# A change to a kernel

A Trainium2 kernel in raw Bass. Each change is traced through the code before it is run; then its result is given, and at the end why.

## The inputs

From the reference program:

~~~python
kernel_name = 'mk_flamingo_gated_d1_seqx_r2_f97a8c'
~~~

The reference program's inputs, by name, type and shape:

~~~text
x: float32 [2, 1024, 2048]
ctx_4096: float32 [2, 2048, 2048]
g_xattn: float32 [1]
g_ffn: float32 [1]
L0_xattn_x1_scale: float32 [1]
L0_xattn_x1_zp: float32 [1]
L0_xattn_x2_scale: float32 [1]
L0_xattn_x2_zp: float32 [1]
L0_ffn_kernel: bool [2048, 2048]
L0_ffn_scale: float32 []
~~~

## The kernel

This version passes the check below.

~~~python
from contextlib import ExitStack
import concourse.bass as bass
from concourse import mybir
def gated_quant_ffn_kernel(nc, x, ctx_in, g_attn, g_ffn, x1_scale, x1_zp, x2_scale, x2_zp, kw, kw_scale, out):
    F32, BF16, F16, F8, U8 = (mybir.dt.float32, mybir.dt.bfloat16, mybir.dt.float16,
                              mybir.dt.float8e4, mybir.dt.uint8)
    ALU, ACT = mybir.AluOpType, mybir.ActivationFunctionType
    AX = mybir.AxisListType
    B, S, D = x.shape
    K = ctx_in.shape[1]
    P = 128
    MT = S // P
    KT = K // P
    W = 512
    NC = D // W
    UK = W // P
    GK = 2
    NG = KT // GK
    EXC = round(D * 0.8)
    INH = -4.0
    EPS = 1e-5
    HS = 1024.0
    MAGIC = 1.5 * 2.0 ** 23
    QMAX = 255.0
    x_t = x.rearrange("b (m p) n -> b m p n", p=P)
    out_t = out.rearrange("b (m p) n -> b m p n", p=P)
    ctx_t = ctx_in.rearrange("b (t p) n -> b p t n", p=P)
    kw_t = kw.rearrange("(t p) n -> p t n", p=P)
    st = ExitStack()
    with st:
        def sb(name, shape, dt):
            return st.enter_context(nc.sbuf_tensor(name, shape, dt))
        def pb(name, shape, dt):
            return st.enter_context(nc.psum_tensor(name, shape, dt))
        def sem(name):
            return st.enter_context(nc.semaphore(name))
        X = sb("X", [P, MT, D], F32)
        A1T = sb("A1T", [P, KT, MT, P], BF16)
        A2 = sb("A2", [P, 2, KT, W], BF16)
        KW = sb("KW", [P, KT, D], F8)
        XT = sb("XT", [P, 2, NC, 2, UK, P], F16)
        stage = sb("stage", [P, 4, GK, W], F32)
        uf = sb("uf", [P, 2, W], F32)
        a1 = sb("a1", [P, 2, W], BF16)
        xn = sb("xn", [P, W], F32)
        hl = sb("hl", [P, 2, 2, W], F16)
        uw = XT[:, :, :, :, :, :].rearrange("p a c h t q -> p (a c h t q)").bitcast(F32)\
            .rearrange("p (a n) -> p a n", n=D)
        aw = [uf[:, :, :].rearrange("p a n -> p (a n)").bitcast(BF16),
              hl[:, :, :, :].rearrange("p a h n -> p (a h n)").bitcast(BF16)]
        acc = sb("acc", [P, GK, W], F16)
        sums = [acc[:, :, :],
                xn[:, :].bitcast(F16).rearrange("p (a n) -> p a n", a=GK)]
        ones = sb("ones", [P, P], F16)
        bn = sb("bn", [P, 2, NC, 6], F32)
        mv1 = sb("mv1", [P, 2, 2], F32)
        mv2 = sb("mv2", [P, 2, 2], F32)
        w1 = sb("w1", [P, 2, 4], F32)
        w2 = sb("w2", [P, 2, 4], F32)
        rs1 = sb("rs1", [P, 2, NC], F32)
        rsum = sb("rsum", [P, 1], F32)
        beta = sb("beta", [P, MT], F32)
        par = sb("par", [P, 32], F32)
        ksc = sb("ksc", [P, 1], F32)
        gate_t = sb("gate_t", [P, 1], F32)
        pcon = sb("pcon", [P, 4], F32)
        CONSTS = 6
        Y = [pb(f"Y{i}", [P, W], F32) for i in range(4)]
        corr = pb("corr", [P, NC, W], F32)
        kw_u8 = KW[:, :, :].bitcast(U8)
        KH = KT // 2
        far = KW[:, :, :].rearrange("p t n -> p (t n)").bitcast(F32)\
            .rearrange("p (s a n) -> p s a n", a=GK, n=W)
        NEAR, FAR = 4, 8
        def staged(g):
            return far[:, g - NEAR] if NEAR <= g < NEAR + FAR else stage[:, g % NEAR]
        (S1, S2, Z1, Z2, GA, GF, KS, R1, R2, C1, C2, D1, D2, N1, N2, TA, TF, AL, AD1, AD2, AK,
         AF) = range(22)
        def pc(i):
            return par[:, i:i + 1]
        scale_in = sem("scale_in")
        gain_in = sem("gain_in")
        x_first = [sem(f"x_first{m}") for m in range(MT)]
        x_next = [sem(f"x_next{i}") for i in range(2)]
        ctx_arrived = [sem(f"ctx_arrived{i}") for i in range(4)]
        far_arrived = [sem(f"far_arrived{i}") for i in range(FAR)]
        kw_in = [sem(f"kw_in{i}") for i in range(2)]
        out_stored = [sem(f"out_stored{i}") for i in range(2)]
        const_ready = sem("const_ready")
        const_step = sem("const_step")
        tanh_ready = sem("tanh_ready")
        par_step = sem("par_step")
        recip_ready = sem("recip_ready")
        center_ready = sem("center_ready")
        par_ready = sem("par_ready")
        kw_ready = sem("kw_ready")
        c_scaled = sem("c_scaled")
        c_rounded = sem("c_rounded")
        a2_ready = sem("a2_ready")
        first_sums = sem("first_sums")
        acc_ready = sem("acc_ready")
        acc_zeroed = sem("acc_zeroed")
        corr_raw = sem("corr_raw")
        corr_ready = sem("corr_ready")
        bn1_parts = sem("bn1_parts")
        var1_ready = sem("var1_ready")
        w1_ready = sem("w1_ready")
        u_scaled = sem("u_scaled")
        u_rounded = sem("u_rounded")
        a1_ready = sem("a1_ready")
        a1_turned = [sem(f"a1_turned{i}") for i in range(2)]
        rsum_ready = sem("rsum_ready")
        beta_ready = sem("beta_ready")
        bn2_parts = sem("bn2_parts")
        var2_ready = sem("var2_ready")
        w2_ready = sem("w2_ready")
        hi_ready = sem("hi_ready")
        xn_ready = sem("xn_ready")
        lo_ready = sem("lo_ready")
        xt_turned = [sem(f"xt_turned{i}") for i in range(2)]
        y_ready = sem("y_ready")
        pre_ready = sem("pre_ready")
        y_taken = sem("y_taken")
        pool_step = sem("pool_step")
        block = st.enter_context(nc.Block())
        half = MT // 2
        first_groups = [(0, 0), (0, 1), (1, 0), (0, 2), (1, 1), (1, 2), (0, 3), (1, 3), (0, 4), (0, 5), (0, 6),
                        (0, 7), (1, 4), (1, 5), (1, 6), (1, 7)]
        def g1(b, c, m):
            if b == 0 and c < 2:
                return first_groups.index((c, m))
            return b * 2 * MT * NC + c * MT + m
        def g2(b, m, q):
            return (2 * b + 1) * MT * NC + NC * m + q
        def a2_users_done(C):
            b, c = divmod(C, NC)
            return g1(b, c, MT - 1) + 1
        def units(L, q=0):
            return L if isinstance(L, int) and L < MT else L * NC + (q - MT * (NC - 1))
        def a1_turns(L, q=0):
            if isinstance(L, int) and L < MT:
                return 16 * (L // 2)
            return L * (8 * NC) + (16 * (q // 2) - 8 * NC * MT + 8 * MT)
        def xt_turns(b, T, q):
            return T * (8 * NC) + (8 * NC * MT * b + 16 * (q // 2))
        PRE_SPANS = [{2: (0, 3), 3: (3, 4)}, {1: (0, 2), 2: (2, 3), 3: (3, 4)}]
        PRES = [MT * len(spans) for spans in PRE_SPANS]
        LO, HI = 2, MT - 2
        def kw_factor(t):
            return 1.0 if (t + 1) * P <= EXC else INH if t * P >= EXC else ksc[:, :]
        def slots(eng, slot):
            for m in range(LO):
                slot(m, m)
            with eng.Fori(0, (HI - LO) // 2) as i:
                m = i * 2 + LO
                slot(m, LO)
                slot(m + 1, LO + 1)
            for m in range(HI, MT):
                slot(m, m)
        @block.sync
        def _(sp):
            def load_x(m):
                sp.dma_start(X[:, m, :], x_t[0, m]).then_inc(x_first[m], 16)
            def load_ctx(g, j=None):
                C, jj = divmod(g, NG)
                b, c = divmod(C, NC)
                if g >= NEAR + FAR:
                    sp.wait_ge(a2_ready, g - 3 if g >= 2 * NEAR + FAR else g - NEAR - FAR + 1)
                arrived = far_arrived[g - NEAR] if NEAR <= g < NEAR + FAR else ctx_arrived[g % NEAR]
                sp.dma_start(staged(g), ctx_t[b, :, jj * GK:(jj + 1) * GK, c * W:(c + 1) * W])\
                    .then_inc(arrived, 16)
            def load_kw(h):
                sp.wait_ge(a2_ready, NEAR + FAR)
                sp.dma_start(kw_u8[:, h * KH:(h + 1) * KH, :], kw_t[:, h * KH:(h + 1) * KH, :])\
                    .then_inc(kw_in[h], 16)
            def turn_tile(L):
                sp.wait_ge(a1_ready, units(L) + 1)
                sp.dma_start_transpose(A1T[:, :, L, :], aw[L % 2]).then_inc(a1_turned[L % 2], 16)
            def turn_a1(L, m, q):
                sp.wait_ge(a1_ready, units(L, q) + 1)
                sp.dma_start_transpose(A1T[:, q * UK:(q + 1) * UK, m, :], a1[:, q % 2])\
                    .then_inc(a1_turned[q % 2], 16)
            def turn_hl(b, T, q, p):
                if q == 0 and (not isinstance(T, int) or b or T >= 2):
                    sp.wait_ge(y_ready, T * NC + (g2(b, 0, 0) - NC) if not isinstance(T, int) or T >= 2
                               else g2(b - 1, MT - 2 + T, NC - 1) + 1)
                sp.wait_ge(lo_ready, T * NC + (b * MT * NC + q + 1))
                sp.dma_start_transpose(XT[:, p, q].rearrange("p h t c -> p (h t) c"),
                                       hl[:, q % 2].rearrange("p h n -> p (h n)"))\
                    .then_inc(xt_turned[q % 2], 16)
            load_x(0)
            sp.wait_ge(scale_in, 16 * 4)
            load_x(1)
            for i, t in ((GA, g_attn), (GF, g_ffn), (KS, kw_scale)):
                sp.dma_start(pc(i), t.rearrange("(a b) -> a b", a=1).broadcast_to([P, 1])).then_inc(gain_in, 16)
            for g in range(4, 8):
                load_ctx(g)
            turn_tile(0)
            load_ctx(8)
            load_ctx(9)
            load_x(2)
            load_ctx(10)
            load_ctx(11)
            turn_tile(1)
            load_ctx(12)
            load_ctx(13)
            load_x(3)
            load_ctx(14)
            load_ctx(15)
            load_x(4)
            turn_tile(2)
            load_x(5)
            turn_tile(3)
            load_x(6)
            turn_tile(4)
            load_x(7)
            for g in range(16, 20):
                load_ctx(g)
            turn_tile(5)
            load_kw(0)
            turn_tile(6)
            load_kw(1)
            turn_tile(7)
            for g in range(20, 4 * NG + 4):
                load_ctx(g)
            for q in range(NC):
                turn_hl(0, 0, q, 0)
            def store_out(b, m, par_):
                sp.wait_ge(y_taken, g2(b, m, NC - 1) + 1)
                sp.dma_start(out_t[b, m], X[:, m, :]).then_inc(out_stored[par_], 16)
            def stored(b, m, p):
                return 16 * (b * half) + 8 * (m - p + 2)
            def load_next(m, p):
                sp.wait_ge(out_stored[p], stored(0, m, p))
                sp.dma_start(X[:, m, :], x_t[1, m]).then_inc(x_next[p], 16)
            def turn_steps(b, m, s, q):
                if s < MT - 1:
                    if q == 0:
                        turn_hl(b, m + 1, 0, (s + 1) % 2)
                    if q < NC - 1:
                        turn_hl(b, m + 1, q + 1, (s + 1) % 2)
            def slot0(m, s):
                for q in range(NC):
                    turn_steps(0, m, s, q)
                    if s < LO:
                        load_ctx(4 * NG + NC * (s + 1) + q)
                    elif s < HI and q < 2:
                        load_ctx(5 * NG + NC + 2 * (s - LO) + q)
                    if s >= 1 and q == 0:
                        store_out(0, m - 1, (s - 1) % 2)
                    if s >= 1 and q == 1:
                        load_next(m - 1, (s - 1) % 2)
                    if s >= 2:
                        turn_a1(m + (MT - 2), m - 2, q)
            for m in range(MT):
                slot0(m, m)
            store_out(0, MT - 1, 1)
            turn_a1(2 * MT - 2, MT - 2, 0)
            turn_a1(2 * MT - 2, MT - 2, 1)
            load_next(MT - 1, 1)
            turn_a1(2 * MT - 2, MT - 2, 2)
            turn_a1(2 * MT - 2, MT - 2, 3)
            for q in range(NC):
                turn_a1(2 * MT - 1, MT - 1, q)
            for g in range(6 * NG + 4, 8 * NG):
                load_ctx(g)
            for q in range(NC):
                turn_hl(1, 0, q, 0)
            def slot1(m, s):
                for q in range(NC):
                    turn_steps(1, m, s, q)
                    if s >= 1 and q == 0:
                        p = (s - 1) % 2
                        sp.wait_ge(out_stored[p], stored(1, m - 3, p))
                        store_out(1, m - 1, p)
            for m in range(MT):
                slot1(m, m)
            sp.wait_ge(out_stored[1], stored(1, MT - 3, 1))
            for q, cols in ((NC - 2, slice(0, D - W)), (NC - 1, slice(D - W, D))):
                sp.wait_ge(y_taken, g2(1, MT - 1, q) + 1)
                sp.dma_start(out_t[1, MT - 1, :, cols], X[:, MT - 1, cols]).then_inc(out_stored[1], 16)
            sp.wait_ge(out_stored[0], 16 * MT)
            sp.wait_ge(out_stored[1], 16 * (MT + 1))
        @block.gpsimd
        def _(pool):
            nc.gpsimd.memset(ones[:, :], 1.0).then_inc(const_ready, 1)
            for i, v in enumerate((EPS, -0.5, HS, -HS)):
                nc.gpsimd.memset(pcon[:, i:i + 1], v).then_inc(const_ready, 1)
            nc.gpsimd.memset(ksc[:, :], 1.0).then_inc(const_step, 1)
            pool.wait_ge(const_step, 1)
            nc.gpsimd.affine_select(out=ksc[:, :], in_=ksc[:, :], compare_op=ALU.is_ge, fill=INH,
                                    base=EXC % P - 1, pattern=[[0, 1]], channel_multiplier=-1)\
                .then_inc(const_ready, 1)
            pool.wait_ge(const_ready, CONSTS)
            pool.wait_ge(recip_ready, 1)
            gt = nc.gpsimd.tensor_tensor
            def rstd1(L, p):
                pool.wait_ge(var1_ready, L + 1)
                if not isinstance(L, int) or L:
                    pool.wait_ge(w1_ready, L)
                w = w1[:, p]
                gt(w[:, 0:1], mv1[:, p, 1:2], pcon[:, 0:1], ALU.add).then_inc(pool_step, 1)
                yield
                gt(w[:, 1:2], w[:, 0:1], pcon[:, 1:2], ALU.pow).then_inc(pool_step, 1)
                yield
                if not isinstance(L, int) or L >= 2:
                    pool.wait_ge(u_scaled, units(L - 2, 3 if not isinstance(L, int) or L >= MT + 2 else 0) + 1)
                gt(w[:, 2:3], w[:, 1:2], pc(R1), ALU.mult).then_inc(pool_step, 1)
                yield
                gt(w[:, 0:1], w[:, 2:3], mv1[:, p, 0:1], ALU.mult).then_inc(pool_step, 1)
                yield
                gt(w[:, 3:4], pc(Z1), w[:, 0:1], ALU.subtract).then_inc(w1_ready, 1)
            def rstd2(T, p):
                pool.wait_ge(var2_ready, T + 1)
                if not isinstance(T, int) or T:
                    pool.wait_ge(w2_ready, T)
                w = w2[:, p]
                gt(w[:, 0:1], mv2[:, p, 1:2], pcon[:, 0:1], ALU.add).then_inc(pool_step, 1)
                yield
                gt(w[:, 1:2], w[:, 0:1], pcon[:, 1:2], ALU.pow).then_inc(pool_step, 1)
                yield
                if not isinstance(T, int) or T >= 2:
                    pool.wait_ge(hi_ready, T * NC - NC)
                    pool.wait_ge(lo_ready, T * NC - NC)
                gt(w[:, 2:3], w[:, 1:2], pcon[:, 2:3], ALU.mult).then_inc(pool_step, 1)
                yield
                gt(w[:, 0:1], w[:, 1:2], pcon[:, 3:4], ALU.mult).then_inc(pool_step, 1)
                yield
                gt(w[:, 3:4], w[:, 0:1], mv2[:, p, 0:1], ALU.mult).then_inc(w2_ready, 1)
            def run(base, gen, n0):
                k = n0
                for _ in gen:
                    k += 1
                    pool.wait_ge(pool_step, base + k)
            def summed(*js):
                for c, j in js:
                    if j == 1:
                        if c >= 2:
                            pool.wait_ge(corr_raw, c - 1)
                    else:
                        pool.wait_ge(first_sums, c * (NG - 1) + j - 1)
                    pool.wait_ge(a2_ready, c * NG + j + 1)
                    left = sums[c % 2] if j > 1 else A2[:, c % 2, 0:GK, :]
                    gt(sums[c % 2], left, A2[:, c % 2, j * GK:(j + 1) * GK, :], ALU.add).then_inc(first_sums, 1)
            todo = [(c, j) for c in range(NC) for j in range(1, NG)]
            run(0, rstd1(0, 0), 0)
            for L in range(1, MT):
                summed(*todo[2 * L - 2:2 * L])
                run(4 * L, rstd1(L, L % 2), 0)
            summed(*todo[2 * MT - 2:])
            for T in range(2):
                run(4 * (MT + T), rstd2(T, T), 0)
            at = 4 * (MT + 2)
            def slot0(m, s):
                base = m * 8 + (at if s == 0 else at - 4 - 4 * (s - HI if s > HI else 0))
                if s < HI:
                    run(base, rstd2(m + 2, s % 2), 0)
                if s >= 1:
                    run(base, rstd1(m + (MT - 1), (s - 1) % 2), 4 if s < HI else 0)
            slots(nc.gpsimd, slot0)
            at += 4 * (HI + MT - 1)
            run(at, rstd1(2 * MT - 1, 1), 0)
            at += 4
            for T in range(2):
                run(at + 4 * T, rstd2(MT + T, T), 0)
            at += 8
            with nc.gpsimd.Fori(0, HI // 2) as i:
                for p in range(2):
                    run(i * 8 + at, rstd2(i * 2 + (MT + 2 + p), p), 4 * p)
        @block.scalar
        def _(act):
            for i, t in ((S1, x1_scale), (S2, x2_scale), (Z1, x1_zp), (Z2, x2_zp)):
                act.dma_start(pc(i), t.rearrange("(a b) -> a b", a=1).broadcast_to([P, 1])).then_inc(scale_in, 16)
            for g in range(4):
                act.dma_start(stage[:, g], ctx_t[0, :, g * GK:(g + 1) * GK, 0:W]).then_inc(ctx_arrived[g], 16)
            act.wait_ge(scale_in, 16 * 4)
            act.wait_ge(recip_ready, 1)
            def ctx_scale(g, s):
                if isinstance(g, int) and NEAR <= g < NEAR + FAR:
                    act.wait_ge(far_arrived[g - NEAR], 16)
                    src = staged(g)
                else:
                    act.wait_ge(ctx_arrived[s], 16 if isinstance(g, int) and g < NEAR else (g - s) * 4 + (16 - 4 * FAR))
                    src = stage[:, s]
                nc.scalar.activation(src, src, ACT.Relu, bias=pc(Z2), scale=pc(R2)).then_inc(c_scaled, 1)
            def ctx_center(g, s, slot, j):
                act.wait_ge(c_rounded, g + 1)
                nc.scalar.activation(A2[:, slot, bass.ds(j * GK, GK), :], stage[:, s], ACT.Identity,
                                     bias=pc(N2)).then_inc(a2_ready, 1)
            def a2_free(C):
                if C >= 2:
                    act.wait_ge(y_ready, a2_users_done(C - 2))
                    if C - 2 < NC:
                        act.wait_ge(first_sums, (NG - 1) * (C - 1))
                    else:
                        act.wait_ge(acc_ready, NG * (C - 1 - NC))
            def scale(*gs):
                for g in gs:
                    ctx_scale(g, g % 4)
            def center(*gs):
                for g in gs:
                    C, j = divmod(g, NG)
                    if j == 0:
                        a2_free(C)
                    ctx_center(g, g % 4, C % 2, j)
            def quantized(C):
                g = C * NG
                center(*range(g, g + 4))
                scale(*range(g + 4, g + 8))
                center(*range(g + 4, g + 8))
            def tile_scale(L):
                act.wait_ge(w1_ready, L + 1)
                if L >= 2:
                    act.wait_ge(a1_ready, L - 1)
                nc.scalar.activation(uw[:, L % 2], X[:, L, :], ACT.Relu, bias=w1[:, L % 2, 3:4],
                                     scale=w1[:, L % 2, 2:3]).then_inc(u_scaled, 1)
            def tile_center(L):
                act.wait_ge(u_rounded, L + 1)
                if L >= 2:
                    act.wait_ge(a1_turned[L % 2], a1_turns(L))
                    act.wait_ge(beta_ready, L - 1)
                nc.scalar.activation(aw[L % 2], uw[:, L % 2], ACT.Identity, bias=pc(N1),
                                     accum_out=rs1[:, L % 2, 0:1]).then_inc(a1_ready, 1)
            def u_scale(L, q, p, m):
                if q == 0:
                    act.wait_ge(w1_ready, L + 1)
                act.wait_ge(a1_ready, units(L, q) - 1 if q >= 2 or not isinstance(L, int) or L > MT else MT)
                nc.scalar.activation(uf[:, q % 2], X[:, m, q * W:(q + 1) * W], ACT.Relu,
                                     bias=w1[:, p, 3:4], scale=w1[:, p, 2:3]).then_inc(u_scaled, 1)
            def u_center(L, q, p):
                act.wait_ge(u_rounded, units(L, q) + 1)
                act.wait_ge(a1_turned[q % 2], a1_turns(L, q))
                if q == 0:
                    act.wait_ge(beta_ready, L - 1)
                nc.scalar.activation(a1[:, q % 2], uf[:, q % 2], ACT.Identity, bias=pc(N1),
                                     accum_out=rs1[:, p, q:q + 1]).then_inc(a1_ready, 1)
            def ln1_tile(L):
                m, p = L % MT, L % 2
                u_scale(L, 0, p, m)
                for q in range(1, NC):
                    u_scale(L, q, p, m)
                    u_center(L, q - 1, p)
                u_center(L, NC - 1, p)
            def hi(b, T, q, p):
                if q == 0:
                    act.wait_ge(w2_ready, T + (b * MT + 1))
                if not isinstance(T, int) or b or T or q >= 2:
                    act.wait_ge(xt_turned[q % 2], xt_turns(b, T, q))
                nc.scalar.activation(hl[:, q % 2, 0], X[:, T, q * W:(q + 1) * W], ACT.Identity,
                                     bias=w2[:, p, 3:4], scale=w2[:, p, 2:3]).then_inc(hi_ready, 1)
            def convert_kw(*tiles):
                for t in tiles:
                    act.wait_ge(kw_in[t // KH], 16)
                    nc.scalar.activation(KW[:, t, :], kw_u8[:, t, :], ACT.Copy, scale=kw_factor(t),
                                         saturate=False).then_inc(kw_ready, 1)
            scale(0, 1, 2, 3)
            tile_scale(0)
            scale(4)
            act.wait_ge(gain_in, 16 * 3)
            nc.scalar.activation(par[:, TA:TF + 1], par[:, GA:GF + 1], ACT.Tanh).then_inc(tanh_ready, 1)
            act.wait_ge(center_ready, 1)
            tile_center(0)
            scale(5, 6, 7)
            tile_scale(1)
            scale(8, 9)
            tile_center(1)
            scale(10, 11)
            tile_scale(2)
            scale(12, 13)
            tile_center(2)
            scale(14, 15)
            for L in range(3, MT):
                tile_scale(L)
                tile_center(L)
            scale(16, 17, 18, 19)
            scale(*range(20, 28))
            convert_kw(0, 1)
            quantized(3)
            convert_kw(*range(2, KT - 4))
            for q in range(NC):
                hi(0, 0, q, 0)
                convert_kw(KT - 4 + q)
            hi(0, 1, 0, 1)
            def split_steps(b, m, s, q):
                if q < NC - 1:
                    if s < MT - 1:
                        hi(b, m + 1, q + 1, (s + 1) % 2)
                elif s < MT - 2:
                    hi(b, m + 2, 0, s % 2)
            def slot0(m, s):
                for q in range(NC):
                    split_steps(0, m, s, q)
                    if s >= 2:
                        u_scale(m + (MT - 2), q, s % 2, m - 2)
                    if s < LO:
                        scale(4 * NG + NC * s + q)
                        center(4 * NG + NC * s + q)
                        if s == LO - 1 and q == NC - 1:
                            a2_free(NC + 1)
                    elif s < HI and q in (1, 2):
                        j = (m - LO) * 2 + (q - 1)
                        sg = (5 * NG + 2 * (s - LO) + q - 1) % 4
                        ctx_scale(j + 5 * NG, sg)
                        ctx_center(j + 5 * NG, sg, 1, j)
                    if s >= 2:
                        u_center(m + (MT - 2), q, s % 2)
            slots(nc.scalar, slot0)
            scale(*range(6 * NG, 6 * NG + 4))
            ln1_tile(2 * MT - 2)
            ln1_tile(2 * MT - 1)
            quantized(6)
            scale(*range(7 * NG, 7 * NG + 4))
            quantized(7)
            for q in range(NC):
                hi(1, 0, q, 0)
            hi(1, 1, 0, 1)
            def slot1(m, s):
                for q in range(NC):
                    split_steps(1, m, s, q)
            slots(nc.scalar, slot1)
        @block.tensor
        def _(pe):
            pe.wait_ge(const_ready, CONSTS)
            def product1(b, c, m):
                C, y, L = b * NC + c, g1(b, c, m), b * MT + m
                if m:
                    pe.wait_ge(a2_ready, NG * (C + 1))
                if b == 0:
                    pe.wait_ge(a1_turned[m % 2], a1_turns(m) + 16)
                else:
                    for q in (NC - 2, NC - 1):
                        pe.wait_ge(a1_turned[q % 2], a1_turns(L, q) + 16)
                if y >= 4:
                    pe.wait_ge(y_taken, y - 3)
                for t in range(KT):
                    if m == 0 and t % GK == 0:
                        pe.wait_ge(a2_ready, NG * C + t // GK + 1)
                    last = nc.tensor.matmul(Y[y % 4][:, :], A1T[:, t, m, :], A2[:, C % 2, t, :],
                                            start=(t == 0), stop=(t == KT - 1))
                last.then_inc(y_ready, 1)
            def column_sums(C):
                if C >= NC:
                    pe.wait_ge(pre_ready, PRES[0])
                    pe.wait_ge(acc_ready, NG * (C + 1 - NC))
                else:
                    pe.wait_ge(first_sums, (NG - 1) * (C + 1))
                for t in range(GK):
                    src = acc[:, t, :] if C >= NC else sums[C % 2][:, t]
                    last = nc.tensor.matmul(corr[:, C % NC, :], ones[:, :], src,
                                            start=(t == 0), stop=(t == GK - 1))
                last.then_inc(corr_raw, 1)
            def product2(b, m, q, p):
                for t in range(KT):
                    if isinstance(m, int) and m == 0 and q == 0 and t % UK == 0:
                        u = t // UK
                        pe.wait_ge(xt_turned[u % 2], xt_turns(b, m, u) + 16)
                    for h in range(2):
                        last = nc.tensor.matmul(Y[q % 4][:, :], XT[:, p, t // UK, h, t % UK, :],
                                                KW[:, t, q * W:(q + 1) * W],
                                                start=(t == 0 and h == 0), stop=(t == KT - 1 and h == 1))
                last.then_inc(y_ready, 1)
            for c, m in first_groups:
                product1(0, c, m)
                if (c, m) in ((1, half - 1), (1, half)):
                    column_sums(0 if m < half else 1)
            for b in range(B):
                for c in range(2 if b == 0 else 0, NC):
                    for m in range(MT):
                        product1(b, c, m)
                        if m == 0 and b * NC + c > NC:
                            column_sums(b * NC + c)
                        if m == 0 and b == 0:
                            column_sums(c)
                def slot(m, s):
                    for q in range(NC):
                        pe.wait_ge(y_taken, m * NC + (g2(b, 0, q) - 3))
                        if q == 0 and s == 0:
                            if b == 0:
                                pe.wait_ge(kw_ready, KT)
                        elif q == 0:
                            for i in (NC - 2, NC - 1):
                                pe.wait_ge(xt_turned[i % 2], xt_turns(b, m, i) + 16)
                        if not isinstance(m, int):
                            nc.tensor.matmul(corr[:, NC - 1, 0:1], ones[:, :], ones[:, 0:1], start=True, stop=True)
                        product2(b, m, q, s % 2)
                    if b == 0 and s == LO - 1:
                        column_sums(NC)
                slots(nc.tensor, slot)
        @block.vector
        def _(dve):
            n = [0]
            def step(ins):
                n[0] += 1
                ins.then_inc(par_step, 1)
                dve.wait_ge(par_step, n[0])
            ts, tt = nc.vector.tensor_scalar, nc.vector.tensor_tensor
            dve.wait_ge(scale_in, 16 * 4)
            nc.vector.reciprocal(par[:, R1:R2 + 1], par[:, S1:S2 + 1]).then_inc(recip_ready, 1)
            def centers():
                z, c, d, ng = (par[:, i:i + 2] for i in (Z1, C1, D1, N1))
                step(ts(c, z, 0.0, QMAX, ALU.max, ALU.min))
                step(ts(c, c, MAGIC, None, ALU.add))
                step(ts(ng, c, -1.0, None, ALU.mult))
                step(ts(c, c, -MAGIC, None, ALU.add))
                tt(d, c, z, ALU.subtract).then_inc(center_ready, 1)
            def gains():
                dve.wait_ge(center_ready, 1)
                dve.wait_ge(gain_in, 16 * 3)
                dve.wait_ge(tanh_ready, 1)
                step(ts(pc(AL), pc(TA), pc(S1), pc(S2), ALU.mult, ALU.mult))
                step(ts(par[:, AD1:AD2 + 1], par[:, D1:D2 + 1], pc(AL), None, ALU.mult))
                ts(pc(AK), pc(AD1), pc(D2), float(K), ALU.mult, ALU.mult).then_inc(par_ready, 1)
                ts(pc(AF), pc(TF), pc(KS), 1.0 / HS, ALU.mult, ALU.mult).then_inc(par_ready, 1)
                dve.wait_ge(par_ready, 2)
            def gate(t):
                nc.vector.memset(t, 0.0)
            def stats(src, k, mv, parts, count, var_ready):
                if not isinstance(count, int) or count > 1:
                    dve.wait_ge(var_ready, count - 1)
                gate(mv)
                for q in range(NC):
                    last = nc.vector.bn_stats(bn[:, k, q], src[:, q * W:(q + 1) * W])
                last.then_inc(parts, 1)
                dve.wait_ge(parts, count)
                gate(gate_t[:, :])
                nc.vector.bn_aggr(mv, bn[:, k]).then_inc(var_ready, 1)
            def stats1(L, m, p, first=None):
                if first is not None:
                    dve.wait_ge(x_first[first], 16)
                else:
                    dve.wait_ge(x_next[p], (m - p) * 8 + 16)
                if not isinstance(L, int) or L >= 2:
                    dve.wait_ge(w1_ready, L - 1)
                stats(X[:, m], 0, mv1[:, p], bn1_parts, L + 1, var1_ready)
            def stats2(b, T, p):
                if isinstance(T, int):
                    dve.wait_ge(y_taken, g1(b, NC - 1, T) + 1)
                if not isinstance(T, int) or b or T >= 2:
                    dve.wait_ge(w2_ready, T + (b * MT - 1))
                    dve.wait_ge(lo_ready, T * NC + (b * MT - 1) * NC)
                stats(X[:, T], 1, mv2[:, p], bn2_parts, T + (b * MT + 1), var2_ready)
            def u_round(L, q):
                dve.wait_ge(u_scaled, units(L, q) + 1)
                ts(uf[:, q % 2], uf[:, q % 2], QMAX, MAGIC, ALU.min, ALU.add).then_inc(u_rounded, 1)
            def row_beta(L, m, p):
                if isinstance(L, int) and L < MT:
                    dve.wait_ge(a1_ready, L + 1)
                    src = rs1[:, p, 0:1]
                else:
                    dve.wait_ge(a1_ready, units(L, NC - 1) + 1)
                    dve.wait_ge(beta_ready, L)
                    nc.vector.reduce_sum(rsum[:, :], rs1[:, p], axis=AX.X).then_inc(rsum_ready, 1)
                    dve.wait_ge(rsum_ready, L - (MT - 1))
                    src = rsum[:, :]
                ts(beta[:, bass.ds(m, 1)], src, pc(AD2), pc(AK), ALU.mult, ALU.add).then_inc(beta_ready, 1)
            def tile_round(L):
                dve.wait_ge(u_scaled, L + 1)
                ts(uw[:, L % 2], uw[:, L % 2], QMAX, MAGIC, ALU.min, ALU.add).then_inc(u_rounded, 1)
            def ctx_round(g, s):
                dve.wait_ge(c_scaled, g + 1)
                src = staged(g) if isinstance(g, int) else stage[:, s]
                ts(src, src, QMAX, MAGIC, ALU.min, ALU.add).then_inc(c_rounded, 1)
            def rounded(*gs):
                for g in gs:
                    ctx_round(g, g % 4)
            def centered(*gs):
                for g in gs:
                    C, j = divmod(g, NG)
                    if j == 0 and C == 2:
                        dve.wait_ge(y_ready, a2_users_done(0))
                        dve.wait_ge(first_sums, NG - 1)
                    dve.wait_ge(c_rounded, g + 1)
                    ts(A2[:, C % 2, j * GK:(j + 1) * GK, :], staged(g), pc(N2), None, ALU.add)\
                        .then_inc(a2_ready, 1)
            def acc_zero(C):
                dve.wait_ge(corr_raw, C)
                nc.vector.memset(acc[:, :, :], 0.0).then_inc(acc_zeroed, 1)
                dve.wait_ge(acc_zeroed, C + 1 - NC)
            def ctx_sum(g, slot, j):
                dve.wait_ge(a2_ready, g + 1)
                if not isinstance(g, int) or g > NC * NG:
                    dve.wait_ge(acc_ready, g - NC * NG)
                tt(acc[:, :, :], acc[:, :, :], A2[:, slot, bass.ds(j * GK, GK), :], ALU.add)\
                    .then_inc(acc_ready, 1)
            def summed(*gs):
                for g in gs:
                    ctx_sum(g, g // NG % 2, g % NG)
            def ctx_granule(g):
                C, j = divmod(g, NG)
                if j == 0:
                    acc_zero(C)
                ctx_round(g, g % 4)
                if j:
                    summed(g - 1)
                if j == NG - 1:
                    summed(g)
            def scale_corr(C):
                dve.wait_ge(corr_raw, C + 1)
                cc = corr[:, C % NC, :]
                ts(cc, cc, pc(AD1), None, ALU.mult).then_inc(corr_ready, 1)
            def pre(b, c, m):
                first, end = PRE_SPANS[b][c]
                dve.wait_ge(corr_ready, b * NC + end)
                dve.wait_ge(beta_ready, b * MT + m + 1)
                if first < c:
                    dve.wait_ge(y_taken, g1(b, c - 1, m) + 1)
                xs = X[:, m, first * W:end * W]
                cs = corr[:, first:end, :].rearrange("p c n -> p (c n)")
                nc.vector.scalar_tensor_tensor(xs, xs, beta[:, m:m + 1], cs, ALU.add, ALU.add)\
                    .then_inc(pre_ready, 1)
            def take1(b, c, m):
                y = g1(b, c, m)
                if c in PRE_SPANS[b]:
                    dve.wait_ge(pre_ready, b * PRES[0] + MT * sorted(PRE_SPANS[b]).index(c) + m + 1)
                dve.wait_ge(y_ready, y + 1)
                xs = X[:, m, c * W:(c + 1) * W]
                nc.vector.scalar_tensor_tensor(xs, Y[y % 4][:, :], pc(AL), xs, ALU.mult, ALU.add)\
                    .then_inc(y_taken, 1)
            def take2(b, m, q):
                dve.wait_ge(y_ready, m * NC + (g2(b, 0, q) + 1))
                xs = X[:, m, q * W:(q + 1) * W]
                nc.vector.scalar_tensor_tensor(xs, Y[q % 4][:, :], pc(AF), xs, ALU.mult, ALU.add)\
                    .then_inc(y_taken, 1)
            def lo(b, T, q, p):
                tu = T * NC + (b * MT * NC + q)
                if q == 0:
                    dve.wait_ge(w2_ready, T + (b * MT + 1))
                if not isinstance(T, int) or b or T or q:
                    dve.wait_ge(lo_ready, tu)
                ts(xn[:, :], X[:, T, q * W:(q + 1) * W], mv2[:, p, 0:1], w2[:, p, 2:3],
                   ALU.subtract, ALU.mult).then_inc(xn_ready, 1)
                dve.wait_ge(xn_ready, tu + 1)
                dve.wait_ge(hi_ready, tu + 1)
                tt(hl[:, q % 2, 1], xn[:, :], hl[:, q % 2, 0], ALU.subtract).then_inc(lo_ready, 1)
            def groups(b, c, ms, beside=lambda m: None):
                ms = list(ms)
                if c in PRE_SPANS[b]:
                    pre(b, c, ms[0])
                for m, after in zip(ms, ms[1:] + [None]):
                    beside(m)
                    if after is not None and c in PRE_SPANS[b]:
                        pre(b, c, after)
                    take1(b, c, m)
            def beside_chunk(C, sums, ahead):
                g = C * NG
                rounds = {2: [g + 4], 3: [g + 5, g + 6], 4: [g + 7]}
                if ahead:
                    rounds.update({6: [g + 8, g + 9], 7: [g + 10, g + 11]})
                adds = {1: [g, g + 1], 2: [g + 2], 3: [g + 3], 4: [g + 4], 5: [g + 5], 6: [g + 6], 7: [g + 7]}
                def beside(m):
                    if sums and m == 0:
                        acc_zero(C)
                    rounded(*rounds.get(m, ()))
                    if sums:
                        summed(*adds.get(m, ()))
                return beside
            def stats_of(L):
                stats1(L, L, L % 2, first=L)
            stats_of(0)
            centers()
            def both(*gs):
                for g in gs:
                    rounded(g)
                    centered(g)
            both(0, 1, 2, 3)
            tile_round(0)
            stats_of(1)
            both(4, 5, 6, 7)
            tile_round(1)
            both(8, 9)
            gains()
            for L in range(2):
                row_beta(L, L, L)
            stats_of(2)
            both(10, 11)
            tile_round(2)
            both(12, 13)
            stats_of(3)
            row_beta(2, 2, 0)
            both(14, 15)
            taken = {3: 2, 4: 2, 5: 2, 6: 1, 7: 1}
            done = 0
            for L in range(3, MT):
                tile_round(L)
                if L + 1 < MT:
                    stats_of(L + 1)
                row_beta(L, L, L % 2)
                for c, m in first_groups[done:done + taken[L]]:
                    take1(0, c, m)
                done += taken[L]
            rounded(16, 17, 18, 19)
            for c, m in first_groups[done:first_groups.index((1, half))]:
                take1(0, c, m)
            plan = {half: ([], [16, 17, 18, 19]), half + 1: ([20, 21],) * 2, half + 2: ([22, 23],) * 2,
                    half + 3: ([24, 25, 26, 27], [])}
            def third_chunk(m):
                rounded(*plan[m][0])
                centered(*plan[m][1])
            groups(0, 1, range(half, MT), third_chunk)
            for c in range(3):
                scale_corr(c)
            groups(0, 2, range(MT), beside_chunk(3, sums=False, ahead=False))
            def last_chunk(b):
                scale_corr(b * NC + NC - 1)
                def split(m):
                    if 0 < m <= 2:
                        stats2(b, m - 1, m - 1)
                    if m >= MT - NC:
                        lo(b, 0, m - (MT - NC), 0)
                groups(b, NC - 1, range(MT), split)
                lo(b, 1, 0, 1)
            last_chunk(0)
            def split_steps(b, m, s, q):
                if s < MT - 2 and q == 2:
                    stats2(b, m + 2, s % 2)
                if q < NC - 1:
                    if s < MT - 1:
                        lo(b, m + 1, q + 1, (s + 1) % 2)
                elif s < MT - 2:
                    lo(b, m + 2, 0, s % 2)
                if q:
                    take2(b, m, q - 1)
                elif s:
                    take2(b, m - 1, NC - 1)
            def slot0(m, s):
                for q in range(NC):
                    split_steps(0, m, s, q)
                    if s < LO:
                        ctx_granule(4 * NG + NC * s + q)
                    elif s < HI and q in (1, 2):
                        j = (m - LO) * 2 + (q - 1)
                        sg = (5 * NG + 2 * (s - LO) + q - 1) % 4
                        ctx_round(j + 5 * NG, sg)
                        ctx_sum(j + 5 * NG, 1, j)
                    if s >= 2:
                        u_round(m + (MT - 2), q)
                    if q == NC - 1 and s >= 1:
                        stats1(m + (MT - 1), m - 1, (s - 1) % 2)
                if s == LO - 1:
                    acc_zero(NC + 1)
                if s >= 2:
                    row_beta(m + (MT - 2), m - 2, s % 2)
            slots(nc.vector, slot0)
            take2(0, MT - 1, NC - 1)
            for q in range(NC):
                u_round(2 * MT - 2, q)
            row_beta(2 * MT - 2, MT - 2, 0)
            groups(1, 0, range(2))
            stats1(2 * MT - 1, MT - 1, 1)
            groups(1, 0, [2])
            for q in range(NC):
                u_round(2 * MT - 1, q)
            row_beta(2 * MT - 1, MT - 1, 1)
            groups(1, 0, range(3, MT), lambda m: rounded(6 * NG + m - NC) if m >= NC else None)
            scale_corr(NC)
            scale_corr(NC + 1)
            groups(1, 1, range(MT), beside_chunk(6, sums=True, ahead=True))
            scale_corr(NC + 2)
            groups(1, 2, range(MT), beside_chunk(7, sums=True, ahead=False))
            last_chunk(1)
            def slot1(m, s):
                for q in range(NC):
                    split_steps(1, m, s, q)
            slots(nc.vector, slot1)
            take2(1, MT - 1, NC - 1)
_INS = ["x", "ctx_4096", "g_xattn", "g_ffn", "L0_xattn_x1_scale", "L0_xattn_x1_zp", "L0_xattn_x2_scale",
        "L0_xattn_x2_zp", "L0_ffn_kernel", "L0_ffn_scale"]
def kernel(**inputs):
    import numpy as np
    import concourse.bacc as bacc
    from concourse.bass_utils import run_bass_kernel_spmd
    nc = bacc.Bacc("TRN2", target_bir_lowering=False, num_devices=1)
    arrays, args = {}, []
    for name in _INS:
        a = np.ascontiguousarray(inputs[name])
        if a.ndim == 0:
            a = a.reshape(1)
        arrays[f"in_{name}"] = a
        args.append(nc.dram_tensor(f"in_{name}", a.shape, mybir.dt.from_np(a.dtype), kind="ExternalInput").ap())
    shape = arrays["in_x"].shape
    out = nc.dram_tensor("out", shape, mybir.dt.float32, kind="ExternalOutput").ap()
    gated_quant_ffn_kernel(nc, *args, out)
    r = run_bass_kernel_spmd(nc, [arrays], core_ids=[0])
    return r.results[0]["out"]
~~~

## The check

Each version is built for the chip and then run in the instruction-level simulator with its race detector on. The run must end, and the outputs must be finite and agree with the reference within bounds. A version can fail by a data race, a semaphore race, a deadlock, NaN or inf, wrong values, a read of memory that it has not written, or a refusal by the build. The simulator fills memory that was never written with NaN and refuses most reads of bytes that still belong to an earlier tile.

## Change 1, to the kernel above

~~~diff
--- before.py
+++ after.py
@@ -72,8 +72,11 @@
         far = KW[:, :, :].rearrange("p t n -> p (t n)").bitcast(F32)\
             .rearrange("p (s a n) -> p s a n", a=GK, n=W)
         NEAR, FAR = 4, 8
+        ROUND = NEAR + FAR
+        def in_far(g):
+            return isinstance(g, int) and g < 2 * ROUND and g % ROUND >= NEAR
         def staged(g):
-            return far[:, g - NEAR] if NEAR <= g < NEAR + FAR else stage[:, g % NEAR]
+            return far[:, g % ROUND - NEAR] if in_far(g) else stage[:, g % NEAR]
         (S1, S2, Z1, Z2, GA, GF, KS, R1, R2, C1, C2, D1, D2, N1, N2, TA, TF, AL, AD1, AD2, AK,
          AF) = range(22)
         def pc(i):
@@ -96,6 +99,7 @@
         kw_ready = sem("kw_ready")
         c_scaled = sem("c_scaled")
         c_rounded = sem("c_rounded")
+        a2_first = sem("a2_first")
         a2_ready = sem("a2_ready")
         first_sums = sem("first_sums")
         acc_ready = sem("acc_ready")
@@ -137,6 +141,8 @@
             return g1(b, c, MT - 1) + 1
         def units(L, q=0):
             return L if isinstance(L, int) and L < MT else L * NC + (q - MT * (NC - 1))
+        def a2(n):
+            return (a2_first, n) if isinstance(n, int) and n <= 3 * NG else (a2_ready, n - 3 * NG)
         def a1_turns(L, q=0):
             if isinstance(L, int) and L < MT:
                 return 16 * (L // 2)
@@ -164,13 +170,13 @@
             def load_ctx(g, j=None):
                 C, jj = divmod(g, NG)
                 b, c = divmod(C, NC)
-                if g >= NEAR + FAR:
-                    sp.wait_ge(a2_ready, g - 3 if g >= 2 * NEAR + FAR else g - NEAR - FAR + 1)
-                arrived = far_arrived[g - NEAR] if NEAR <= g < NEAR + FAR else ctx_arrived[g % NEAR]
+                if g >= ROUND:
+                    sp.wait_ge(*a2(g - NEAR + 1 if g >= 2 * ROUND + NEAR else g - ROUND + 1))
+                arrived = far_arrived[g % ROUND - NEAR] if in_far(g) else ctx_arrived[g % NEAR]
                 sp.dma_start(staged(g), ctx_t[b, :, jj * GK:(jj + 1) * GK, c * W:(c + 1) * W])\
                     .then_inc(arrived, 16)
             def load_kw(h):
-                sp.wait_ge(a2_ready, NEAR + FAR)
+                sp.wait_ge(*a2(2 * ROUND))
                 sp.dma_start(kw_u8[:, h * KH:(h + 1) * KH, :], kw_t[:, h * KH:(h + 1) * KH, :])\
                     .then_inc(kw_in[h], 16)
             def turn_tile(L):
@@ -207,21 +213,27 @@
             load_x(3)
             load_ctx(14)
             load_ctx(15)
+            turn_tile(2)
             load_x(4)
-            turn_tile(2)
             load_x(5)
             turn_tile(3)
             load_x(6)
+            load_x(7)
             turn_tile(4)
-            load_x(7)
             for g in range(16, 20):
                 load_ctx(g)
             turn_tile(5)
+            for g in range(20, 24):
+                load_ctx(g)
+            turn_tile(6)
+            for g in range(24, 28):
+                load_ctx(g)
+            turn_tile(7)
             load_kw(0)
-            turn_tile(6)
+            for g in range(28, 32):
+                load_ctx(g)
             load_kw(1)
-            turn_tile(7)
-            for g in range(20, 4 * NG + 4):
+            for g in range(32, 36):
                 load_ctx(g)
             for q in range(NC):
                 turn_hl(0, 0, q, 0)
@@ -339,15 +351,17 @@
                             pool.wait_ge(corr_raw, c - 1)
                     else:
                         pool.wait_ge(first_sums, c * (NG - 1) + j - 1)
-                    pool.wait_ge(a2_ready, c * NG + j + 1)
+                    pool.wait_ge(*a2(c * NG + j + 1))
                     left = sums[c % 2] if j > 1 else A2[:, c % 2, 0:GK, :]
                     gt(sums[c % 2], left, A2[:, c % 2, j * GK:(j + 1) * GK, :], ALU.add).then_inc(first_sums, 1)
             todo = [(c, j) for c in range(NC) for j in range(1, NG)]
             run(0, rstd1(0, 0), 0)
+            ahead, done = (0, 2, 4, 3, 2, 0, 1, 1), 0
             for L in range(1, MT):
-                summed(*todo[2 * L - 2:2 * L])
+                summed(*todo[done:done + ahead[L]])
+                done += ahead[L]
                 run(4 * L, rstd1(L, L % 2), 0)
-            summed(*todo[2 * MT - 2:])
+            summed(*todo[done:])
             for T in range(2):
                 run(4 * (MT + T), rstd2(T, T), 0)
             at = 4 * (MT + 2)
@@ -376,11 +390,12 @@
             act.wait_ge(scale_in, 16 * 4)
             act.wait_ge(recip_ready, 1)
             def ctx_scale(g, s):
-                if isinstance(g, int) and NEAR <= g < NEAR + FAR:
-                    act.wait_ge(far_arrived[g - NEAR], 16)
+                if in_far(g):
+                    act.wait_ge(far_arrived[g % ROUND - NEAR], 16 * (g // ROUND + 1))
                     src = staged(g)
                 else:
-                    act.wait_ge(ctx_arrived[s], 16 if isinstance(g, int) and g < NEAR else (g - s) * 4 + (16 - 4 * FAR))
+                    act.wait_ge(ctx_arrived[s], 16 * (g // ROUND + 1) if isinstance(g, int) and g < 2 * ROUND
+                                else (g - s) * 4 + (16 - 4 * 2 * FAR))
                     src = stage[:, s]
                 nc.scalar.activation(src, src, ACT.Relu, bias=pc(Z2), scale=pc(R2)).then_inc(c_scaled, 1)
             def ctx_center(g, s, slot, j):
@@ -469,14 +484,18 @@
             scale(12, 13)
             tile_center(2)
             scale(14, 15)
-            for L in range(3, MT):
-                tile_scale(L)
+            tile_scale(3)
+            tile_center(3)
+            tile_scale(4)
+            for L in range(4, MT):
+                if L + 1 < MT:
+                    tile_scale(L + 1)
                 tile_center(L)
-            scale(16, 17, 18, 19)
-            scale(*range(20, 28))
-            convert_kw(0, 1)
+                if L > 4:
+                    scale(2 * L + 6, 2 * L + 7)
+            scale(*range(22, 28))
             quantized(3)
-            convert_kw(*range(2, KT - 4))
+            convert_kw(*range(0, KT - 4))
             for q in range(NC):
                 hi(0, 0, q, 0)
                 convert_kw(KT - 4 + q)
@@ -524,7 +543,7 @@
             def product1(b, c, m):
                 C, y, L = b * NC + c, g1(b, c, m), b * MT + m
                 if m:
-                    pe.wait_ge(a2_ready, NG * (C + 1))
+                    pe.wait_ge(*a2(NG * (C + 1)))
                 if b == 0:
                     pe.wait_ge(a1_turned[m % 2], a1_turns(m) + 16)
                 else:
@@ -534,7 +553,7 @@
                     pe.wait_ge(y_taken, y - 3)
                 for t in range(KT):
                     if m == 0 and t % GK == 0:
-                        pe.wait_ge(a2_ready, NG * C + t // GK + 1)
+                        pe.wait_ge(*a2(NG * C + t // GK + 1))
                     last = nc.tensor.matmul(Y[y % 4][:, :], A1T[:, t, m, :], A2[:, C % 2, t, :],
                                             start=(t == 0), stop=(t == KT - 1))
                 last.then_inc(y_ready, 1)
@@ -671,13 +690,13 @@
                         dve.wait_ge(first_sums, NG - 1)
                     dve.wait_ge(c_rounded, g + 1)
                     ts(A2[:, C % 2, j * GK:(j + 1) * GK, :], staged(g), pc(N2), None, ALU.add)\
-                        .then_inc(a2_ready, 1)
+                        .then_inc(a2_first, 1)
             def acc_zero(C):
                 dve.wait_ge(corr_raw, C)
                 nc.vector.memset(acc[:, :, :], 0.0).then_inc(acc_zeroed, 1)
                 dve.wait_ge(acc_zeroed, C + 1 - NC)
             def ctx_sum(g, slot, j):
-                dve.wait_ge(a2_ready, g + 1)
+                dve.wait_ge(*a2(g + 1))
                 if not isinstance(g, int) or g > NC * NG:
                     dve.wait_ge(acc_ready, g - NC * NG)
                 tt(acc[:, :, :], acc[:, :, :], A2[:, slot, bass.ds(j * GK, GK), :], ALU.add)\
@@ -778,24 +797,30 @@
             stats_of(3)
             row_beta(2, 2, 0)
             both(14, 15)
-            taken = {3: 2, 4: 2, 5: 2, 6: 1, 7: 1}
+            taken = {3: 2, 4: 2, 5: 2, 6: 2, 7: 1}
             done = 0
             for L in range(3, MT):
                 tile_round(L)
-                if L + 1 < MT:
-                    stats_of(L + 1)
+                if L == 3:
+                    stats_of(4)
+                if L + 2 < MT:
+                    stats_of(L + 2)
                 row_beta(L, L, L % 2)
                 for c, m in first_groups[done:done + taken[L]]:
                     take1(0, c, m)
                 done += taken[L]
-            rounded(16, 17, 18, 19)
-            for c, m in first_groups[done:first_groups.index((1, half))]:
+                if L > 5:
+                    rounded(2 * L + 4, 2 * L + 5)
+            left = first_groups[done:first_groups.index((1, half))]
+            for i, (c, m) in enumerate(left):
                 take1(0, c, m)
-            plan = {half: ([], [16, 17, 18, 19]), half + 1: ([20, 21],) * 2, half + 2: ([22, 23],) * 2,
-                    half + 3: ([24, 25, 26, 27], [])}
+                if i < 2:
+                    rounded(20 + 2 * i, 21 + 2 * i)
+            plan = {half: ([24, 25], [16, 17, 18, 19]), half + 1: ([26, 27], [20, 21, 22, 23])}
             def third_chunk(m):
-                rounded(*plan[m][0])
-                centered(*plan[m][1])
+                if m in plan:
+                    centered(*plan[m][1])
+                    rounded(*plan[m][0])
             groups(0, 1, range(half, MT), third_chunk)
             for c in range(3):
                 scale_corr(c)
~~~

### Trace

1. The hunks, in order (MT=8, NC=4, KT=16, NG=8, GK=2, P=128, W=512).
 - `ROUND`=12, `in_far`, `staged`: far slots take g 4..11 and 16..23; `stage` takes 0..3, 12..15 and 24 up.
 - New semaphore `a2_first`; helper `a2(n)` picks it for integer n<=24, else `a2_ready` at n-24.
 - SP: `load_ctx`, `load_kw` waits; order of x loads, tile transposes, ctx loads and kw loads.
 - Pool: `summed` wait; sums per tile set by `ahead`.
 - ACT: `ctx_scale` thresholds; tile loop pipelined by one; scales 16..21 inside it; `convert_kw(0, 1)` moved after `quantized(3)`.
 - PE: `product1` waits.
 - DVE: `centered` increments `a2_first`; `ctx_sum` wait; order of stats, takes, rounds and centers.

2. Does each count on the split semaphore name the right granule? `centered` runs on 0..15 (`both`) and 16..23 (`plan`): 24 increments, all DVE, in g order. ACT's `ctx_center` starts at g=24 (`quantized(3)`), so `a2_ready` n-24 fits. `product1` with C=2 asks `a2(17)`..`a2(24)`, all first; C=3 asks `a2_ready` 1..8. In the dynamic loop `ctx_sum(j + 5 * NG, ...)` has a non-integer g, taking `a2_ready`, g+1-24. Every old waiter (`load_ctx`, `load_kw`, `summed`, `product1`, `ctx_sum`) goes through `a2`. The split is needed, since ACT may centre 24 while DVE centres 20..23; two separate counters keep the counts unambiguous.

3. Are staging slots overwritten early? For 12<=g<28 the wait is `a2(g-11)`, the centring of g-12: load 12 waits 1 (granule 0, stage[0]); load 16 waits 5 (granule 4, far 0); load 23 waits 12 (granule 11, far 7); load 24 waits 13 (granule 12, stage[0]). From 28 it is `a2(g-3)`: load 28 waits `a2_ready` 1, granule 24. Each is the last reader of that slot.

4. Arrival counts. Far: `16 * (g // ROUND + 1)` gives 16 for 4..11 and 32 for 16..23. Stage: 16 for 0..3, 32 for 12..15; g=24 gives 24*4+16-64=48, g=28 gives 64, g=40 gives 112, the seventh load of slot 0 (0,12,24,28,32,36,40). A second load on one semaphore is issued only after the earlier granule was centred, which follows ACT's wait on the first through `c_scaled`. The Trainium skill's DMA page warns that two DMAs in flight sharing a semaphore can satisfy a wait early; here they are never in flight together.

5. KW aliases far: KW is 16*2048 = 32768 bytes a partition, far 8*2*512*4 = 32768. `load_kw` waits `a2(24)`, so granule 23, the last in far, has been read. Scaling and rounding of each slot precede its centring. `convert_kw` still waits `kw_in`.

6. ACT's tile pipeline. Order: scale 3, centre 3, scale 4, then scale 5, centre 4, scale 6, centre 5, scale 7, centre 6, centre 7. `tile_scale(5)` waits `a1_ready` 4, so centre 3 has left `uw[:, 1]`; `tile_scale(6)` waits 5, centre 4. No wait names a later instruction on ACT. `tile_center` still waits the transpose of L-2 and `beta_ready` L-1 before rewriting `aw` and `rs1`.

7. Statistics are a tile further ahead. stats 5 rewrites `mv1[:, 1]`: `stats1` waits `w1_ready` 4, so rstd1(3) has read it. `bn[:, 0]` is protected by `var1_ready` 5 before stats 5. rstd1(5) replaces the `w1` scale after `u_scaled` 4, i.e. `tile_scale(3)`. Closed for 6 (`w1_ready` 5) and 7 (6) likewise.

8. Could Pool's larger `ahead` hold back rstd1 and close a cycle? L=1 sums need `a2_first` 3, from `both(0, 1, 2, 3)`, before `tile_round(1)`. L=2 takes (0,3)..(0,6), needing 7; DVE has centred 7 before `tile_round(2)`. L=3 takes (0,7),(1,1),(1,2), needing 11; `both(10, 11)` precedes `tile_round(3)`. L=4 needs 13, L=6 14, L=7 15; all 16 are centred before the loop at L=3. The remainder starts at (1,7), needing 16. Sums total 2+4+3+2+0+1+1=13, no gap; `run(4 * L, ...)` bases depend only on rstd steps.

9. Could the DVE loop starve? L=3: stats 4 and 5 need x loads that SP issues after `turn_tile(2)`, i.e. `a1_ready` 3, whose `tile_round(2)` is past. row_beta(3) needs centre 3. L=4: row_beta(4) needs centre 4, behind `tile_scale(5)`, behind rstd1(5), behind stats 5, issued at L=3. That is why stats moved ahead. stats 6 needs x 6, loaded after `turn_tile(3)`, ready. L=5: centre 5 sits behind scale 6 and stats 6 (L=4). L=6: centre 6 sits behind scales 16,17, whose loads follow `turn_tile(4)`, and scale 7, stats 7 (L=5). L=7: scales 18,19 were loaded before `turn_tile(5)`. Each link is earlier.

10. Takes: 2+2+2+2+1=9 groups, leaving (0,5),(0,6),(0,7). At L=6 they are (0,3),(1,3), both tile 3 and below; at L=7 (0,4). PE's `column_sums(0)` after (1,3) needs `first_sums` 7, satisfied by Pool's L=3. PE's `y_taken` lag of 3 is met in the same order of `first_groups`.

11. Rounds 16..27. The DVE sequence 16,17 / 18,19 / 20..23 / 24,25 / 26,27 is ascending; ACT's scales 16..21 then 22..27 are ascending too. Loads 20..27 follow `turn_tile(5)` and `turn_tile(6)`, waiting at most `a2_first` 16. Nothing needs the centring of 16 before scale 27, since 24..27 use `stage`, freed by 12..15. `centered(16)` waits `y_ready` 12 and `first_sums` 7, so A2 slot 0 is free.

12. SP's new tail: `load_kw(0)` waits 24, then load 28 waits `a2_ready` 1. Does ACT stall behind it? `quantized(3)` centres 24..27 first, needing `c_rounded` 25..28 and the release of slot 1 (`y_ready` 16, `first_sums` 14); all come from DVE's `third_chunk`, Pool and PE without scale 28. Then scale 28 follows load 28. DVE reaches 24 centred at m=5, before asking `rounded(28)` in the chunk-2 groups. `load_kw(1)` after load 31 waits nothing newer; `convert_kw` follows `quantized(3)` on ACT, and load 35 waits `a2_ready` 8, already past by then. No cycle.

13. Operands: no new instruction type, no new tile, one more semaphore; slices keep their shapes. The removed early `convert_kw(0, 1)` was a producer only for `kw_ready`, which PE awaits at 16.

14. No fault stands. The riskiest access is the second ctx round in far followed by the kw load over it; `sp.wait_ge(*a2(2 * ROUND))` closes it, and the ordering of stats ahead of tile scales closes the pipelining. The forecast is a pass, with residual risk in a missed queue-order cycle.

Verdict before the run: it passes the check (chance of passing: 93 in 100).

### Result

The version passed the check.

## Why change 1 passed

A near version failed with a semaphore race:

~~~text
SemaphoreRace: Activation (I-1094) increments semaphore 138:a2_ready from 24 to 25 and is not ordered after SP (I-121)'s wait for it >= 24, which can be met by DVE (I-5138) (incremented it to 21), DVE (I-5140) (incremented it to 22), DVE (I-5142) (incremented it to 23), DVE (I-5144) (incremented it to 24) and also by DVE (I-5138) (incremented it to 21), DVE (I-5140) (incremented it to 22), DVE (I-5142) (incremented it to 23) and this update: on hardware the wait may pass after either.
~~~

From that version to this one (the hunks that bear on the fault; 3 others are left out):

~~~diff
--- before.py
+++ after.py
@@ -100,4 +100,5 @@
         c_scaled = sem("c_scaled")
         c_rounded = sem("c_rounded")
+        a2_first = sem("a2_first")
         a2_ready = sem("a2_ready")
         first_sums = sem("first_sums")
@@ -141,4 +142,6 @@
         def units(L, q=0):
             return L if isinstance(L, int) and L < MT else L * NC + (q - MT * (NC - 1))
+        def a2(n):
+            return (a2_first, n) if isinstance(n, int) and n <= 3 * NG else (a2_ready, n - 3 * NG)
         def a1_turns(L, q=0):
             if isinstance(L, int) and L < MT:
@@ -169,10 +172,10 @@
                 b, c = divmod(C, NC)
                 if g >= ROUND:
-                    sp.wait_ge(a2_ready, g - NEAR + 1 if g >= 2 * ROUND + NEAR else g - ROUND + 1)
+                    sp.wait_ge(*a2(g - NEAR + 1 if g >= 2 * ROUND + NEAR else g - ROUND + 1))
                 arrived = far_arrived[g % ROUND - NEAR] if in_far(g) else ctx_arrived[g % NEAR]
                 sp.dma_start(staged(g), ctx_t[b, :, jj * GK:(jj + 1) * GK, c * W:(c + 1) * W])\
                     .then_inc(arrived, 16)
             def load_kw(h):
-                sp.wait_ge(a2_ready, 2 * ROUND)
+                sp.wait_ge(*a2(2 * ROUND))
                 sp.dma_start(kw_u8[:, h * KH:(h + 1) * KH, :], kw_t[:, h * KH:(h + 1) * KH, :])\
                     .then_inc(kw_in[h], 16)
@@ -551,5 +554,5 @@
                 for t in range(KT):
                     if m == 0 and t % GK == 0:
-                        pe.wait_ge(a2_ready, NG * C + t // GK + 1)
+                        pe.wait_ge(*a2(NG * C + t // GK + 1))
                     last = nc.tensor.matmul(Y[y % 4][:, :], A1T[:, t, m, :], A2[:, C % 2, t, :],
                                             start=(t == 0), stop=(t == KT - 1))
@@ -688,5 +691,5 @@
                     dve.wait_ge(c_rounded, g + 1)
                     ts(A2[:, C % 2, j * GK:(j + 1) * GK, :], staged(g), pc(N2), None, ALU.add)\
-                        .then_inc(a2_ready, 1)
+                        .then_inc(a2_first, 1)
             def acc_zero(C):
                 dve.wait_ge(corr_raw, C)
~~~

The weak point is the hand-over of centring from DVE to ACT at granule 24. In `third_chunk`, `plan[half]` rounds 24 and 25 after centring 16 to 19, and 20 to 23 are centred only at `half + 1`. ACT's `ctx_center` for 24 waits `c_rounded` 25 and `a2_free(3)` (`y_ready` 16, `first_sums` 14), none of which needs centring 20 to 23.

With one counter, ACT's increment could stand in for a DVE one. The near run reports exactly this: SP's wait for 24 can be met by DVE's four increments to 21, 22, 23 and 24, or by the first three plus ACT's. Only `load_kw` asks 24 on SP, so I-121 is likely its first half and I-1094 likely the centring of 24. The rule is that an increment which a wait does not count, and which could stand in for one that it counts, must be ordered after that wait or after the increments that it counts; by the message, ACT's is not ordered after the wait, and it can also take the place of DVE's fourth.

Here `centered` ends in `.then_inc(a2_first, 1)`, and `a2(n)` sends integer counts up to `3 * NG` = 24 to it. `a2_first` is incremented by DVE alone, in order; `a2_ready` by ACT alone. The per-granule wait in `product1` moves too: with one counter, PE could have read granules of chunk 2 before they were written.

On a chip. No chip run of this version is shown, and a pass in the simulator leaves that open.

The trace in hindsight. The forecast was right. Step 2 decided it: ACT may centre 24 while DVE centres 20 to 23, so two counters are needed. That matches the near run's message; step 14 named the same `load_kw` wait. Recounted: `a2(24)` for `load_kw`, loads 24 to 27 waiting 13 to 16, stage threshold 112 at g=40, 13 Pool sums and nine takes all hold.



The pass settles, for the simulator only, the doubt left in step 14 about a missed queue-order cycle.

To carry over. When a change moves rounds ahead of the same engine's remaining increments on a counter that a second engine shares, and those rounds release the second engine, check whether the second engine can increment before the first has finished and before a wait that counts the first's increments has passed; if so, give each engine its own semaphore and recount every wait on it.
